# A change to a kernel

A Trainium2 kernel in raw Bass. Each change is traced through the code before it is run; then its result is given, and at the end why.

## The inputs

From the reference program:

~~~python
kernel_name = 'mk_decoder_postln_d1_seqx_r4_cb35d7'
~~~

The reference program's inputs, by name, type and shape:

~~~text
x: float32 [4, 1024, 256]
ctx_1024: float32 [4, 64, 256]
L0_attn_W_in: float32 [512, 256]
L0_attn_conv_w: float32 [256, 1, 5]
L0_attn_conv_b: float32 [256]
L0_attn_a_param: float32 [256]
L0_attn_W_out: float32 [256, 256]
L0_attn_ln_w: float32 [256]
L0_attn_ln_b: float32 [256]
L0_xattn_Wq: float32 [256, 256]
L0_xattn_Wk: float32 [256, 256]
L0_xattn_Wv: float32 [256, 256]
L0_xattn_gru_wih: float32 [768, 256]
L0_xattn_gru_whh: float32 [768, 256]
L0_xattn_gru_bih: float32 [768]
L0_xattn_gru_bhh: float32 [768]
L0_xattn_slot_norm_w: float32 [256]
L0_xattn_input_norm_w: float32 [256]
L0_ffn_gate_w: float32 [8, 256]
L0_ffn_expert_w: float32 [8, 256, 256]
~~~

## The kernel

This version passes the check below. Parts that the changes do not touch are left out, as marked.

~~~python
from contextlib import ExitStack
import concourse.bass as bass
from concourse import mybir
ALU = mybir.AluOpType
ACT = mybir.ActivationFunctionType
F32 = mybir.dt.float32
F32R = mybir.dt.float32r
I32 = mybir.dt.int32
AX_X = mybir.AxisListType.X
P = 128
BANK = 512
EPS_LN = 1e-5
EPS_RMS = 1e-6
EPS_ATTN = 1e-6
B = 4
ITERS = 3
RSQRT_SEED = 0x5F3759DF
PASSES = ((0, 0), (1, 0), (0, 1))
def decoder_layer(nc, x, xT, ctxT, vecs, w_inT, w_outT, wq, wkT, wvT, wihT, whhT, gateT, expertT,
                  lnw, lnb, ident_in, order_in, out, x1_dram):
    TOK, D = x.shape
    M = ctxT.shape[1] // B
    T = TOK // B
    C = D // P
    J = T // BANK
    TJ = BANK // P
    NT = T // P
    G3 = wihT.shape[1]
    E = gateT.shape[1]
# ... lines 30 to 34 left out
    U = J * C
    SCALE = float(D) ** -0.5
    ROW = D + 2
    REGION = P + TOK
    NS = E + 1
    CW = P + NS
    NTL = TOK // P + E - 1
    TG = 3
    NG = NTL // TG
# ... lines 44 to 50 left out
    rows = nc.dram_tensor("sorted_rows", (E * REGION + P, ROW), F32, kind="Internal").ap()
# ... lines 52 to 55 left out
    with root:
        def space(stack, side=None):
            def sb(name, shape, dt=F32):
                return stack.enter_context(nc.sbuf_tensor(name, shape, dt, side=side))
            return sb
        def sem(name):
            return root.enter_context(nc.semaphore(name))
        sb = space(root)
        psum = root.enter_context(nc.psum_tensor("psum", [P, 8, BANK], F32))
        slots = [sb("slots_hi", [P, C, B, T], F32R), sb("slots_lo", [P, C, B, T], F32R)]
        full = sb("slots_full", [P, C, B, T])
# ... lines 67 to 72 stand in the diff
        order = sb("order", [P, E])
        epsc = sb("epsc", [P, 3])
        consts_in, consts_set = sem("consts_in"), sem("consts_set")
        s_hi, s_lo, sq_done, ssum_done = sem("s_hi"), sem("s_lo"), sem("sq_done"), sem("ssum_done")
        def col(c, i):
            return vec[:, c, i:i + 1]
        def rsqrt_steps(eng, link, v, y, t, eps):
            link(eng.tensor_scalar(v, v, eps, None, ALU.add))
            link(eng.tensor_scalar(t.bitcast(I32), v.bitcast(I32), 1, None, ALU.logical_shift_right))
            link(eng.tensor_scalar(y.bitcast(I32), t.bitcast(I32), -1, RSQRT_SEED, ALU.mult, ALU.add))
            for _ in range(3):
# ... lines 84 to 94 left out
        w1_in = sem("w1_in")
        pad_set, pad_saved = sem("pad_set"), sem("pad_saved")
        pad = gru[:, 2 * B - 1, 0:ROW]
        x_in = [sem(f"x_in_{i}") for i in range(2)]
        xt_in = sem("xt_in")
        gate_mm, val_mm, gate_ev, val_ev = sem("gate_mm"), sem("val_mm"), sem("gate_ev"), sem("val_ev")
        tap_act, tap_pool, conv = sem("tap_act"), sem("tap_pool"), sem("conv")
        gated, scanned = sem("gated"), sem("scanned")
        out_mm, res_done, xb_done = sem("out_mm"), sem("res_done"), sem("xb_done")
        bn1, agg1, bn2, agg2, mul_done, add_done = (
            sem("bn1"), sem("agg1"), sem("bn2"), sem("agg2"), sem("mul_done"), sem("add_done"))
        ln_ln, ln_rs, ln_nm, n1_done, n2_done = (
            sem("ln_ln"), sem("ln_rs"), sem("ln_nm"), sem("n1_done"), sem("n2_done"))
        x1_saved, x1_T, x1_ev = sem("x1_saved"), sem("x1_T"), sem("x1_ev")
        ctx_in, w2_in, w4_in = sem("ctx_in"), sem("w2_in"), sem("w4_in")
        ctx_sq, ctx_ms, ctx_ln, ctx_rs, ctx_n = (
            sem("ctx_sq"), sem("ctx_ms"), sem("ctx_ln"), sem("ctx_rs"), sem("ctx_n"))
        k_mm, k_ev, v_mm, v_ev = sem("k_mm"), sem("k_ev"), sem("v_mm"), sem("v_ev")
        fold_mm, fold_ev, fold_hi, fold_lo = sem("fold_mm"), sem("fold_ev"), sem("fold_hi"), sem("fold_lo")
        vp_mm, vp_hi, vp_lo, wh_hi, wh_lo = sem("vp_mm"), sem("vp_hi"), sem("vp_lo"), sem("wh_hi"), sem("wh_lo")
        bias_set, fold_zero = sem("bias_set"), sem("fold_zero")
# ... lines 116 to 143 left out
        gat = sbg("gathered", [P, 4 * TG, ROW])
# ... lines 145 to 181 left out
        with nc.Block() as block:
            @block.sync
            def _(sp):
# ... lines 185 to 228 left out
            def _(act):
# ... lines 230 to 342 left out
            def _(pool):
# ... lines 344 to 398 left out
            def _(pe):
# ... lines 400 to 486 left out
            def _(dve):
# ... lines 488 to 561 left out
                def second(b):
                    for j in range(J):
# ... lines 564 to 567 left out
                        dve.wait_ge(n1_done, NT * b + TJ * (j + 1))
# ... lines 569 to 571 left out
                        dve.tensor_tensor(part, part, xt[:, tiles(j), :], ALU.add).then_inc(add_done, 1)
# ... lines 573 to 606 left out
        prep.close()
        p1.close()
        score_mm, topped, exped, inverted = sem("score_mm"), sem("topped"), sem("exped"), sem("inverted")
        stack_hi, stack_lo, d_mm, d_ln, d_rd = sem("stack_hi"), sem("stack_lo"), sem("d_mm"), sem("d_ln"), sem("d_rd")
        attn_done, at_hi, at_lo = sem("attn_done"), sem("at_hi"), sem("at_lo")
        r_mm, hn_mm, xn_mm, z_mm = sem("r_mm"), sem("hn_mm"), sem("xn_mm"), sem("z_mm")
        r_act, z_act, n_act, t_dve, t2_dve = sem("r_act"), sem("z_act"), sem("n_act"), sem("t_dve"), sem("t2_dve")
        d_pool, e_dve, s_dve = sem("d_pool"), sem("e_dve"), sem("s_dve")
        ss_hi, ss_lo, ss_mm, ss_ln, rstd_done = (
            sem("ss_hi"), sem("ss_lo"), sem("ss_mm"), sem("ss_ln"), sem("rstd_done"))
# ... lines 617 to 629 stand in the diff
            sem("var_done"), sem("ln_done"), sem("rs_done"), sem("nm_done"), sem("idx_done"), sem("out_ready"))
        out_saved = [sem(f"out_saved_{r}") for r in range(4)]
        late = ExitStack()
# ... lines 633 to 639 stand in the diff
        cum4 = [sbl(f"cum4_{i}", [P, E, TJ + 1]) for i in range(2)]
        late.close()
        tmp = ExitStack()
        sb4 = space(tmp)
# ... lines 644 to 654 left out
        ones_f = sb4("ones_f", [P, P])
# ... lines 656 to 660 left out
        reset8 = sb4("reset8", [P, E, NT + 1])
        reset4 = sb4("reset4", [P, E, TJ + 1])
# ... lines 663 to 668 left out
        PAIRS = ITERS * 2
        QU = 2 * U
        NB = 2 * J
# ... lines 672 to 688 stand in the diff
        def row_slot(n):
            return n % (3 * NT)
        def table(r, w):
# ... lines 692 to 698 left out
        t_base, t_off, t_dup = (gru[:, 7, i * NTL:(i + 1) * NTL].bitcast(I32) for i in range(1, 4))
# ... lines 700 to 711 left out
        def block_of(i):
            return i // J, blk(i % J)
# ... lines 714 to 716 left out
            return t[:].rearrange("p (j n) -> p j n", j=J)
        with nc.Block() as block:
            @block.sync
# ... lines 720 to 727 stand in the diff
                sp.wait_ge(ss_mm, NB * PAIRS)
                sp.wait_ge(ss_lo, NB * PAIRS)
                sp.wait_ge(ssum_done, NB * PAIRS)
                for i in range(NB + 2):
                    load_x1(i)
                sp.wait_ge(tile_mm, 2 * NT)
                sp.dma_start(ew, chunks(expertT)).then_inc(ew_in, 16)
# ... lines 735 to 748 stand in the diff
                def mean_squares(f, m):
                    n = NB * f + m
                    h, j = m // J, m % J
                    pe.wait_ge(ss_lo, n + 1)
                    if m == 0 and f > 0:
                        pe.wait_ge(d_ln, f)
                    for d in range(2):
                        last = pe.matmul(psum[:, S_B + j, :], mean_h[h][:], ssp[d][:, n % 2, :],
# ... lines 757 to 762 stand in the diff
                    for j in range(J):
                        todo = [(h, c, w, d) for h in range(2) for c in range(C) for w, d in PASSES]
                        for i, (h, c, w, d) in enumerate(todo):
# ... lines 766 to 769 left out
                def sums(f):
                    pe.wait_ge(stack_lo, f + 1)
                    for j in range(J):
                        for d in range(2):
                            last = pe.matmul(psum[:, S_B + j, :], ones_h[:], stack[d][:, blk(j)],
                                             start=d == 0, stop=d == 1)
# ... lines 776 to 782 stand in the diff
                def token_tile(n):
                    b, i = n // NT, n // TJ
# ... lines 785 to 804 stand in the diff
                        last = pe.matmul(psum[:, BANK_OF[n], c * CW:(c + 1) * CW], full[:, c, b, tok_cols],
                                         eyeg[:, c, :], start=True, stop=True)
                    last.then_inc(tile_mm, 1)
# ... lines 808 to 820 stand in the diff
                    h, j, c = place(q)
                    b, u = seq(k, h), QU * k + q
                    between = between or {}
                    def hidden(gate):
                        return [(wh[w][:, i, gate * D + c * P:gate * D + (c + 1) * P], slots[d][:, i, b, blk(j)])
                                for i in range(C) for w, d in PASSES]
                    def update(gate):
                        return [(vp[w][:, b, gate * D + c * P:gate * D + (c + 1) * P],
                                 at[(2 * k + h) % 3][:, blk(j)]) for w in range(2)]
                    def run(bank, pairs, start=True, stop=True):
                        for i, (w, d) in enumerate(pairs):
                            last = pe.matmul(psum[:, bank, :], w, d, start=start and i == 0,
                                             stop=stop and i == len(pairs) - 1)
                        return last
                    if u > 1:
                        pe.wait_ge(r_act, u - 1)
                    run(R_B + u % 2, hidden(0), stop=False)
                    if q % U == 0:
                        pe.wait_ge(at_lo, 2 * k + h + 1)
                    run(R_B + u % 2, update(0), start=False).then_inc(r_mm, 1)
                    if "R" in between:
                        between["R"]()
                    if u > 0:
                        pe.wait_ge(t_dve, u)
                    run(HN_B, hidden(2)).then_inc(hn_mm, 1)
                    if "HN" in between:
                        between["HN"]()
                    if u > 0:
                        pe.wait_ge(t2_dve, u)
                    run(XN_B, update(2)).then_inc(xn_mm, 1)
                    if "XN" in between:
                        between["XN"]()
                    if u > 1:
# ... lines 854 to 862 stand in the diff
                        last = pe.transpose(psum[:, i % 2, c * P:(c + 1) * P],
                                            gat[:, i % (4 * TG), c * P:(c + 1) * P], ident[:])
                    last.then_inc(turn_mm, 1)
                def expert(i):
# ... lines 867 to 869 left out
                    off = pe.value_load(t_off[0:1, i:i + 1], min_val=0, max_val=(E - 1) * D)
                    for c in range(C):
                        last = pe.matmul(psum[:, 2 + i % 6, 0:D], wT[:, i % TG, c, :], ew[:, c, bass.ds(off, D)],
# ... lines 873 to 878 left out
                for m in range(NB):
                    mean_squares(0, m)
                scores(0)
                sums(0)
                mean_squares(1, 0)
                mean_squares(1, 1)
                def first_squares(f):
                    mean_squares(f, 0)
                    mean_squares(f, 1)
# ... lines 888 to 921 stand in the diff
                turn(1)
                for i in range(NTL):
                    expert(i)
# ... lines 925 to 927 left out
            def _(act):
# ... lines 929 to 934 left out
                def rms(f):
# ... lines 936 to 939 left out
                    act.activation(pair_banks(inv), psum[:, S_B:S_B + J, :], ACT.Ln,
                                   bias=epsc[:, 0:1]).then_inc(ss_ln, 1)
                    act.wait_ge(ss_ln, f + 1)
# ... lines 943 to 947 left out
                def normaliser(f):
                    act.wait_ge(d_mm, f + 1)
                    act.preload_act_table_set("natural_log_exp_and_others")
                    act.activation(pair_banks(inv), psum[:, S_B:S_B + J, :], ACT.Ln,
                                   bias=epsc[:, 1:2]).then_inc(d_ln, 1)
                    act.wait_ge(d_ln, f + 1)
                    act.activation(inv[:], inv[:], ACT.Exp, scale=-1.0).then_inc(d_rd, 1)
                def r_gate(k, q):
                    c, u = q % C, QU * k + q
                    act.wait_ge(r_mm, u + 1)
                    if u > 2:
                        act.wait_ge(s_dve, u - 2)
                    act.activation(X(u), psum[:, R_B + u % 2, :], ACT.Sigmoid,
                                   bias=brz[:, c, 0:1]).then_inc(r_act, 1)
# ... lines 962 to 965 left out
                def z_gate(k, q):
                    c, u = q % C, QU * k + q
                    act.wait_ge(z_mm, u + 1)
                    if u > 2:
                        act.wait_ge(s_dve, u - 2)
                    act.activation(Z(u), psum[:, Z_B + u % 2, :], ACT.Sigmoid,
                                   bias=brz[:, c, 1:2]).then_inc(z_act, 1)
                def squares(k, m):
                    h, j = m // J, m % J
                    act.wait_ge(s_dve, QU * k + C * (m + 1))
                    act.wait_ge(ssum_done, NB * (k + 2) + m)
                    act.activation(sqb[:], full[:, :, seq(k, h), blk(j)], ACT.Square).then_inc(sq_done, 1)
                def row(n):
                    act.wait_ge(score_ev, n + 1)
                    if n >= 3 * NT:
                        act.wait_ge(row_out[0], 16 * NT)
                    wide = psum[:, BANK_OF[n], 0:C * CW].rearrange("p (c w) -> p c w", c=C)[:, :, 0:P]
                    act.activation(rowb[:, row_slot(n), 0:D].rearrange("p (c w) -> p c w", c=C), wide, ACT.Identity,
                                   bias=scs[:, n, E:E + 1]).then_inc(row_ev, 1)
                def row_square(n):
                    act.wait_ge(row_ev, n + 1)
                    if n > 0:
                        act.wait_ge(sq_ev, n)
                    act.activation(junk[:], rowb[:, row_slot(n), 0:D], ACT.Square,
                                   accum_out=ssq[:, n:n + 1]).then_inc(sq_ev, 1)
# ... lines 991 to 1020 left out
                for k in range(LAST):
                    later, prev = k + 2 < PAIRS, k > 0
# ... lines 1023 to 1050 left out
                    if later:
# ... lines 1052 to 1057 left out
                    z_gate(k, 6)
                    if later:
                        squares(k, 2)
# ... lines 1061 to 1077 stand in the diff
                        row_square(second)
                    if third is not None:
                        row(third)
                    z_gate(LAST, q)
                    if third is not None:
                        row_square(third)
                    if fourth is not None:
                        row(fourth)
                        row_square(fourth)
# ... lines 1087 to 1103 left out
            def _(pool):
                def difference(k, q):
                    h, j, c = place(q)
                    u = QU * k + q
                    pool.wait_ge(n_act, u + 1)
                    if u > 1:
                        pool.wait_ge(e_dve, u - 1)
                    pool.tensor_tensor(DF(u), full[:, c, seq(k, h), blk(j)], X(u), ALU.subtract).then_inc(d_pool, 1)
                def add_squares(k, m):
# ... lines 1113 to 1116 left out
                    pool.tensor_tensor(square_sum(f, m), sqb[:, 0, :], sqb[:, 1, :], ALU.add).then_inc(ssum_done, 1)
# ... lines 1118 to 1125 left out
                def add_x1(i):
                    b, cols = block_of(i)
                    pool.wait_ge(x1_in3[i % 2], 16 * (i // 2 + 1))
                    pool.wait_ge(s_dve, UL - QU + C * (i + 1))
                    pool.tensor_tensor(full[:, :, b, cols], full[:, :, b, cols], x1b[:, i % 2],
                                       ALU.add).then_inc(w_add, 1)
                def send_row(n, g):
                    pool.wait_ge(dest_set, g + 1)
                    pool.wait_ge(side_set, 2 * (g + 1))
                    pool.wait_ge(row_ev, n + 1)
                    pool.indirect_dma_start(rows[:], bass.IndirectOffsetOnAxis(dest[:, n:n + 1], 0),
                                            rowb[:, row_slot(n), :], None, bounds_check=E * REGION - 1,
                                            oob_is_err=False).then_inc(row_out[g], 16)
# ... lines 1139 to 1154 left out
                pool.memset(ones_f[:], 1.0).then_inc(rc_set, 1)
                pool.memset(reset8[:], 1.0).then_inc(rc_set, 1)
                pool.memset(reset4[:], 1.0).then_inc(rc_set, 1)
                pool.wait_ge(rc_set, 9)
                pool.tensor_scalar(tri[:], tri[:], 0.0, None, ALU.is_ge).then_inc(rc_set, 1)
                pool.memset(reset8[:, :, 0:1], 0.0).then_inc(rc_set, 1)
                pool.memset(reset4[:, :, 0:1], 0.0).then_inc(rc_set, 1)
# ... lines 1162 to 1164 left out
                for k in range(LAST):
                    later, prev = k + 2 < PAIRS, 0 < k
# ... lines 1167 to 1170 left out
                    difference(k, 1)
                    if prev:
                        low(k - 1, 3, 1)
                    for m in range(3):
                        difference(k, 2 * m + 2)
                        if later:
                            add_squares(k, m)
                            low(k, m, 0)
                        difference(k, 2 * m + 3)
                        if later:
# ... lines 1181 to 1211 stand in the diff
                    pool.wait_ge(out_saved[r], 16 * TG * len(range(r, NG, 4)))
            @block.vector
            def _(dve):
# ... lines 1215 to 1236 left out
                def attention(f):
# ... lines 1238 to 1241 left out
                    for h in range(2):
# ... lines 1243 to 1249 left out
                        dve.tensor_tensor(a[other, :], sc[mine, :], a[mine, :].bitcast(F32),
                                          ALU.subtract).then_inc(at_lo, 1)
                def hidden_part(k, q):
                    c, u = q % C, QU * k + q
                    dve.wait_ge(r_act, u + 1)
                    dve.wait_ge(hn_mm, u + 1)
                    dve.scalar_tensor_tensor(out=X(u), in0=psum[:, HN_B, :], scalar=col(c, V_BHH + 2), in1=X(u),
                                             op0=ALU.add, op1=ALU.mult).then_inc(t_dve, 1)
                def input_part(k, q):
                    u = QU * k + q
                    dve.wait_ge(t_dve, u + 1)
                    dve.wait_ge(xn_mm, u + 1)
                    dve.tensor_tensor(X(u), psum[:, XN_B, :], X(u), ALU.add).then_inc(t2_dve, 1)
                def candidate(k, q):
                    hidden_part(k, q)
                    input_part(k, q)
                def mix(k, q):
# ... lines 1267 to 1272 left out
                    dve.tensor_tensor(full[:, c, seq(k, h), blk(j)], X(u), Z(u), ALU.add).then_inc(s_dve, 1)
                def high(k, m):
                    h, j = m // J, m % J
                    dve.wait_ge(s_dve, QU * k + C * (m + 1))
                    dve.tensor_copy(slots[0][:, :, seq(k, h), blk(j)],
                                    full[:, :, seq(k, h), blk(j)]).then_inc(s_hi, 1)
                def settle(k, q):
                    mix(k, q)
                    if q % C == C - 1 and k + 2 < PAIRS:
                        high(k, q // C)
                def gate_centre():
                    dve.wait_ge(g_mean, 1)
                    gm = psum[:, S_B, 0:E].rearrange("p (a n) -> p a n", a=1).broadcast_to([P, C, E])
                    dve.tensor_tensor(eyeg[:, :, P:P + E], eyeg[:, :, P:P + E], gm, ALU.subtract).then_inc(g_set, 1)
                def score(n):
                    dve.wait_ge(tile_mm, n + 1)
                    halves = psum[:, BANK_OF[n], 0:C * CW].rearrange("p (c w) -> p w c", c=C)[:, P:CW, :]
                    dve.reduce_sum(scs[:, n, :], halves, AX_X).then_inc(score_ev, 1)
                def choose(g):
                    t0, n = GROUPS[g]
                    link = Chain(dve, route, 7 * g)
                    points, r, v = scs[:, t0:t0 + n, 0:E], rt[:, 0:n, :], mx[:, 0, 0:n]
                    h1, c1 = hot(g), cum(g)
                    def each(a):
                        return a.rearrange("p (t n) -> p t n", n=1).broadcast_to([P, n, E])
                    ranked = order[:].rearrange("p (t n) -> p t n", t=1).broadcast_to([P, n, E])
                    dve.wait_ge(score_ev, t0 + n)
                    link(dve.reduce_max(v, points, AX_X))
                    link(dve.tensor_tensor(r, points, each(v), ALU.is_ge))
                    link(dve.tensor_tensor(r, r, ranked, ALU.mult))
                    link(dve.reduce_max(v, r, AX_X))
                    link(dve.tensor_tensor(h1[:, :, 1:1 + n].rearrange("p e t -> p t e"), r, each(v), ALU.is_equal))
                    if g == 0:
                        dve.wait_ge(rc_set, 14)
# ... lines 1307 to 1313 stand in the diff
                    t0, n = GROUPS[g]
                    v = rt[:].rearrange("p t e -> p (t e)")[:, 0:E * n].rearrange("p (e t) -> p e t", e=E)
                    dve.wait_ge(rank_mm, g + 1)
                    dve.tensor_tensor(v, rank_rows(g), hot(g)[:, :, 1:1 + n], ALU.mult).then_inc(dest_step, 1)
                    dve.wait_ge(dest_step, 2 * g + 1)
                    dve.reduce_sum(mx[:, 1, 0:n], v.rearrange("p e t -> p t e"), AX_X).then_inc(dest_step, 1)
                    dve.wait_ge(dest_step, 2 * g + 2)
                    dve.tensor_copy(dest[:, t0:t0 + n], mx[:, 1, 0:n]).then_inc(dest_set, 1)
# ... lines 1322 to 1333 stand in the diff
                    dve.wait_ge(s_dve, UL + QU - C + c + 1)
                    dve.tensor_tensor(full[:, c, b, cols], full[:, c, b, cols], x1b[:, 1, c, :],
                                      ALU.add).then_inc(w_last, 1)
                def add_ident(c):
                    dve.wait_ge(ew_in, 16)
                    part = ew[:, c].rearrange("p (e d) -> p e d", d=D)[:, :, c * P:(c + 1) * P]
                    eye = ident[:].rearrange("p (a n) -> p a n", a=1).broadcast_to([P, E, P])
                    dve.scalar_tensor_tensor(out=part, in0=eye, scalar=2.0, in1=part, op0=ALU.mult,
                                             op1=ALU.add).then_inc(ew_id, 1)
                def tile_table():
# ... lines 1344 to 1349 left out
                    dve.wait_ge(cnt_mm, 1)
# ... lines 1351 to 1369 left out
                    dve.tensor_scalar(t_base, t_first, float(P), None, ALU.add).then_inc(base_set, 1)
# ... lines 1371 to 1381 left out
                def variance(g):
                    dve.wait_ge(agg, TG * (g + 1))
                    dve.tensor_tensor(mv3[:, g % 2, :, 1], mv3[:, g % 2, :, 1], ring_part(g, D),
                                      ALU.add).then_inc(var_done, 1)
                def out_index(g):
                    if g >= 4:
                        dve.wait_ge(out_saved[g % 4], 16 * TG * (g // 4))
                    dve.tensor_tensor(oidx[:, g % 4, :], ring_part(g, D + 1).bitcast(I32),
                                      t_dup[:, TG * g:TG * (g + 1)], ALU.add).then_inc(idx_done, 1)
# ... lines 1391 to 1405 left out
                for k in range(LAST):
                    later, prev = k + 2 < PAIRS, k > 0
                    candidate(k, 0)
                    if k > 0:
                        settle(k - 1, QU - 1)
                    candidate(k, 1)
                    settle(k, 0)
                    if prev:
# ... lines 1414 to 1419 stand in the diff
                    if later:
                        ss_low(k + 2, 0)
                    candidate(k, 4)
                    weights(k + 1)
                    settle(k, 3)
                    candidate(k, 5)
                    settle(k, 4)
                    if later:
                        ss_low(k + 2, 1)
# ... lines 1429 to 1512 stand in the diff
                        statistics(i)
                    variance(g)
                    out_index(g)
                    offset(g)
        tmp.close()
        p2.close()
_NAMES = ['x', 'xT', 'ctxT', 'vecs', 'w_inT', 'w_outT', 'wq', 'wkT', 'wvT', 'wihT', 'whhT', 'gateT', 'expertT',
          'lnw', 'lnb', 'ident', 'order']
def kernel(x, ctx_1024, L0_attn_W_in, L0_attn_conv_w, L0_attn_conv_b, L0_attn_a_param, L0_attn_W_out, L0_attn_ln_w,
# ... lines 1522 to 1530 left out
    rows = x_.reshape(-1, d)
# ... lines 1532 to 1560 left out
~~~

## The check

Each version is built for the chip and then run in the instruction-level simulator with its race detector on. The run must end, and the outputs must be finite and agree with the reference within bounds. A version can fail by a data race, a semaphore race, a deadlock, NaN or inf, wrong values, a read of memory that it has not written, or a refusal by the build. The simulator fills memory that was never written with NaN and refuses most reads of bytes that still belong to an earlier tile. The race detector takes semaphore waits and drains, with what follows from them, as order. Queue order serves between TensorE's matmuls and transposes, except in the row-tile case below; on another engine it does not order a compute instruction's write after an earlier compute instruction's read, whatever the distance. It also counts as data races, when nothing orders them, two engines on one PSUM bank and 32-partition quadrant, reads included; two matmuls from different row tiles of one tiling mode into one bank and quadrant; and two Pool instructions in which different Q7 cores both read or both write the same 16 partitions, the cores being counted from each operand's start partition. A wait on an engine's compute instruction covers its earlier compute instructions. Most reads of SBUF or PSUM bytes last written under another tensor's name are refused, padding included.

## Change 1, to the kernel above

~~~diff
--- before.py
+++ after.py
@@ -67,6 +67,9 @@
         gru = sb("gru", [P, 2 * B, BANK])
         vec = sb("vec", [P, C, NV])
         ident = sb("ident", [P, P])
+        over_means = ExitStack()
+        scs = space(over_means)("token_scores", [P, B * NT, NS])
+        over_means.close()
         mean_h = [sb(f"mean_half{h}", [P, P], F32R) for h in range(2)]
         ones_h = sb("ones_halves", [P, P], F32R)
         mean_f = sb("mean_f", [P, P])
@@ -617,13 +620,14 @@
         rc_set, gw_in, eye_set, g_mean, g_set = (
             sem("rc_set"), sem("gw_in"), sem("eye_set"), sem("g_mean"), sem("g_set"))
         x1_in3 = [sem(f"x1_in3_{r}") for r in range(2)]
-        w_add, w_last, ew_in, ew_id = sem("w_add"), sem("w_last"), sem("ew_in"), sem("ew_id")
+        w_add, w_mid, w_last, ew_in, ew_id = sem("w_add"), sem("w_mid"), sem("w_last"), sem("ew_in"), sem("ew_id")
         tile_mm, score_ev, row_ev, sq_ev = sem("tile_mm"), sem("score_ev"), sem("row_ev"), sem("sq_ev")
         route, rank_mm, dest_step, dest_set, side_set = (
             sem("route"), sem("rank_mm"), sem("dest_step"), sem("dest_set"), sem("side_set"))
-        row_out = [sem(f"row_out_{g}") for g in range(5)]
+        row_out = [sem(f"row_out_{g}") for g in range(6)]
         cnt_mm, tab, base_set, more_set = sem("cnt_mm"), sem("tab"), sem("base_set"), sem("more_set")
         gat_in = [sem(f"gat_in_{r}") for r in range(4)]
+        gat_first = [sem(f"gat_first_{i}") for i in range(3)]
         turn_mm, turn_ev, y_mm, bn_done, agg = (
             sem("turn_mm"), sem("turn_ev"), sem("y_mm"), sem("bn_done"), sem("agg"))
         var_done, ln_done, rs_done, nm_done, idx_done, out_ready = (
@@ -633,7 +637,6 @@
         sbl = space(late)
         rowb = sbl("row_block", [P, 3 * NT, ROW])
         x1b = sbl("x1_block", [P, 2, C, BANK])
-        scs = sbl("token_scores", [P, B * NT, NS])
         hot8 = [sbl(f"hot8_{i}", [P, E, NT + 1]) for i in range(2)]
         cum8 = [sbl(f"cum8_{i}", [P, E, NT + 1]) for i in range(2)]
         hot4 = [sbl(f"hot4_{i}", [P, E, TJ + 1]) for i in range(2)]
@@ -672,17 +675,19 @@
         LAST = PAIRS - 1
         UL = QU * LAST
         ew = full[:, :, 0:2, :].rearrange("p c b t -> p c (b t)")
-        GROUPS = ((0, NT), (NT, NT), (2 * NT, NT), (3 * NT, TJ), (3 * NT + TJ, TJ))
+        GROUPS = ((0, NT), (NT, NT), (2 * NT, TJ), (2 * NT + TJ, TJ), (3 * NT, TJ), (3 * NT + TJ, TJ))
         NGRP = len(GROUPS)
-        BANK_OF = (6, 7, 6, 7, 6, 7, 6, 7, 6, 7, 6, 6, 7, 6, 7, 6, 7, 6, 6, 7, 6, 7, 6, 7, 7, 0, 1, 2, 5, 7, 0, 1)
-        BEFORE = (None, None, 0, 1, 2, 3, 4, 5, 6, 7, 8, 10, None, 11, 12, 13, 14, 15, 17, None, 18, 19, 20, 21, 23,
-                  None, None, None, None, 24, 25, 26)
-        RANK_B = (7, 7, 6, 4, 6)
+        BANK_OF = (6, 7, 6, 7, 6, 7, 6, 7, 7, 6, 7, 6, 7, 6, 7, 6, 6, 7, 6, 7, 7, 6, 7, 6, 6, 7, 6, 7, 0, 1, 2, 5)
+        BEFORE = (None, None, 0, 1, 2, 3, 4, 5, 7, None, 8, 9, 10, 11, 12, 13, 15, None, 16, 17, 19, None, 20, 21,
+                  23, None, 24, 25, None, None, None, None)
+        DEST_BEFORE = {9: 1, 17: 3, 21: 5, 25: 7}
+        RANK_B = (6, 7, 6, 7, 4, 6)
+        RANK_BEFORE = (7, 15, 19, 23, None, 27)
         CNT_B = 3
         def hot(g):
-            return hot8[g % 2] if g < 3 else hot4[g % 2]
+            return hot8[g] if g < 2 else hot4[g % 2]
         def cum(g):
-            return cum8[g % 2] if g < 3 else cum4[g % 2]
+            return cum8[g] if g < 2 else cum4[g % 2]
         def rank_rows(g):
             n = GROUPS[g][1]
             return psum[:, RANK_B[g], 0:E * n].rearrange("p (e t) -> p e t", e=E)
@@ -720,8 +725,10 @@
             def _(sp):
                 def load_x1(i):
                     b, cols = block_of(i)
-                    if i >= 2:
+                    if 2 <= i < 5:
                         sp.wait_ge(w_add, i - 1)
+                    if i >= 5:
+                        sp.wait_ge(w_mid, i - 4)
                     sp.dma_start(x1b[:, i % 2], x1_f[:, :, b, cols]).then_inc(x1_in3[i % 2], 16)
                 sp.wait_ge(rc_set, 9)
                 sp.dma_start(eyeg[:, :, P:P + E], chunks(gateT)).then_inc(gw_in, 16)
@@ -735,14 +742,19 @@
                 for i in range(NB + 2, 2 * NB):
                     load_x1(i)
                 sp.wait_ge(base_set, 1)
+                def row_of(i):
+                    return sp.value_load(t_base[0:1, i:i + 1], min_val=0, max_val=E * REGION)
+                first_rows = [row_of(i) for i in range(TG)]
                 for g, (_, n) in enumerate(GROUPS):
                     sp.wait_ge(row_out[g], 16 * n)
-                for g in range(NG):
+                for i in range(TG):
+                    sp.dma_start(gat[:, i, :], rows[bass.ds(first_rows[i], P), :]).then_inc(gat_first[i], 16)
+                for g in range(1, NG):
                     if g >= 4:
                         sp.wait_ge(turn_mm, TG * (g - 3))
                         sp.wait_ge(idx_done, g - 3)
                     for i in range(TG * g, TG * (g + 1)):
-                        at_row = sp.value_load(t_base[0:1, i:i + 1], min_val=0, max_val=E * REGION)
+                        at_row = row_of(i)
                         sp.dma_start(gat[:, i % (4 * TG), :], rows[bass.ds(at_row, P), :]).then_inc(gat_in[g % 4], 16)
             @block.tensor
             def _(pe):
@@ -757,6 +769,8 @@
                                          start=h == 0 and d == 0, stop=h == 1 and d == 1)
                     last.then_inc(ss_mm, 1)
                 def scores(f):
+                    if f == 1:
+                        pe.wait_ge(g_set, 1)
                     pe.wait_ge(s_hi, NB * f + NB)
                     pe.wait_ge(s_lo, NB * f + NB)
                     pe.wait_ge(ss_ln, f + 1)
@@ -776,7 +790,7 @@
                     last.then_inc(d_mm, 1)
                 def gate_mean():
                     pe.wait_ge(gw_in, 16)
-                    pe.wait_ge(d_ln, PAIRS)
+                    pe.wait_ge(ss_ln, 2)
                     for c in range(C):
                         last = pe.matmul(psum[:, S_B, 0:E], mean_f[:], eyeg[:, c, P:P + E], start=c == 0, stop=c == C - 1)
                     last.then_inc(g_mean, 1)
@@ -785,20 +799,24 @@
                     if n == 0:
                         pe.wait_ge(g_set, 1)
                         pe.wait_ge(eye_set, C)
-                    if i < 2 * B - 1:
+                    if i < 3:
                         pe.wait_ge(w_add, i + 1)
+                    elif i < 2 * B - 1:
+                        pe.wait_ge(w_mid, i - 2)
                     else:
                         pe.wait_ge(w_last, C)
                     if BEFORE[n] is not None:
                         pe.wait_ge(score_ev, BEFORE[n] + 1)
                         pe.wait_ge(row_ev, BEFORE[n] + 1)
-                    if n in (12, 19):
-                        pe.wait_ge(dest_step, 1 if n == 12 else 3)
-                    if n in (25, 26):
-                        pe.wait_ge(r_act, UL + QU - 26 + n)
-                    if n == 27:
+                    if n in DEST_BEFORE:
+                        pe.wait_ge(dest_step, DEST_BEFORE[n])
+                    if n < 2:
+                        pe.wait_ge(d_ln, PAIRS)
+                    if n in (28, 29):
+                        pe.wait_ge(r_act, UL + QU - 29 + n)
+                    if n == 30:
                         pe.wait_ge(z_act, UL + QU - 1)
-                    if n == 28:
+                    if n == 31:
                         pe.wait_ge(t2_dve, UL + QU)
                     tok_cols = slice((n % NT) * P, (n % NT + 1) * P)
                     for c in range(C):
@@ -808,13 +826,11 @@
                 def ranks(g):
                     n = GROUPS[g][1]
                     pe.wait_ge(route, 7 * (g + 1))
-                    if g < 3:
-                        pe.wait_ge(score_ev, (10, 17, 23)[g])
-                        pe.wait_ge(row_ev, (10, 17, 23)[g])
-                    if g == 3:
+                    if g == 4:
                         pe.wait_ge(t_dve, UL + QU)
-                    if g == 4:
-                        pe.wait_ge(dest_step, 5)
+                    else:
+                        pe.wait_ge(score_ev, RANK_BEFORE[g])
+                        pe.wait_ge(row_ev, RANK_BEFORE[g])
                     pe.matmul(rank_rows(g), tri[:], hot(g)[:, :, 1:1 + n], start=True, stop=False)
                     pe.matmul(rank_rows(g), ones_f[:], cum(g)[:, :, 0:n], start=False, stop=True).then_inc(rank_mm, 1)
                 def unit(k, q, between=None):
@@ -854,9 +870,11 @@
                         pe.wait_ge(z_act, u - 1)
                     run(Z_B + u % 2, hidden(1) + update(1)).then_inc(z_mm, 1)
                 def turn(i):
-                    if i % TG == 0:
-                        g = i // TG
-                        pe.wait_ge(gat_in[g % 4], 16 * TG * (g // 4 + 1))
+                    g = i // TG
+                    if g == 0:
+                        pe.wait_ge(gat_first[i], 16)
+                    elif i % TG == 0:
+                        pe.wait_ge(gat_in[g % 4], 16 * TG * (g // 4 + (g % 4 > 0)))
                     if i > 1:
                         pe.wait_ge(turn_ev, i - 1)
                     for c in range(C):
@@ -888,34 +906,38 @@
                 for k in range(LAST):
                     unit(k, 0)
                     unit(k, 1, {"XN": lambda: mean_squares(k + 1, 2)})
-                    unit(k, 2, {"R": lambda: mean_squares(k + 1, 3)})
+                    unit(k, 2, {"R": lambda: mean_squares(k + 1, 3), "XN": lambda: None if k else gate_mean()})
                     scores(k + 1)
                     unit(k, 3)
                     unit(k, 4)
                     unit(k, 5, {"XN": lambda: sums(k + 1)})
                     unit(k, 6)
-                    unit(k, 7, {"R": (lambda: first_squares(k + 2)) if k + 2 < PAIRS else gate_mean})
-                unit(LAST, 0, {"R": lambda: token_tile(0), "HN": lambda: token_tile(1), "XN": lambda: token_tile(2)})
+                    if k + 2 < PAIRS:
+                        unit(k, 7, {"R": lambda: first_squares(k + 2)})
+                def tile(n):
+                    return lambda: token_tile(n)
+                unit(LAST - 1, 7, {"R": tile(0), "HN": tile(1), "XN": tile(2)})
                 token_tile(3)
-                unit(LAST, 1, {"R": lambda: token_tile(4), "HN": lambda: token_tile(5), "XN": lambda: token_tile(6)})
+                unit(LAST, 0, {"R": tile(4), "HN": tile(5), "XN": tile(6)})
                 token_tile(7)
-                unit(LAST, 2, {"R": lambda: token_tile(8), "HN": lambda: token_tile(9), "XN": lambda: token_tile(10)})
-                ranks(0)
-                unit(LAST, 3, {"R": lambda: token_tile(11), "HN": lambda: token_tile(12), "XN": lambda: token_tile(13)})
+                unit(LAST, 1, {"HN": lambda: ranks(0), "XN": tile(8)})
+                token_tile(9)
+                token_tile(10)
+                unit(LAST, 2, {"R": tile(11), "HN": tile(12), "XN": tile(13)})
                 token_tile(14)
-                unit(LAST, 4, {"R": lambda: token_tile(15), "HN": lambda: token_tile(16), "XN": lambda: token_tile(17)})
-                ranks(1)
-                unit(LAST, 5, {"R": lambda: token_tile(18), "HN": lambda: token_tile(19)})
-                token_tile(20)
-                unit(LAST, 6, {"R": lambda: token_tile(21), "HN": lambda: token_tile(22), "XN": lambda: token_tile(23)})
-                unit(LAST, 7, {"HN": lambda: ranks(2), "XN": lambda: token_tile(24)})
-                for n in range(25, 4 * NT):
+                unit(LAST, 3, {"R": tile(15), "HN": lambda: ranks(1), "XN": tile(16)})
+                token_tile(17)
+                unit(LAST, 4, {"R": tile(18), "HN": tile(19)})
+                unit(LAST, 5, {"R": lambda: ranks(2), "HN": tile(20), "XN": tile(21)})
+                token_tile(22)
+                unit(LAST, 6, {"R": tile(23)})
+                unit(LAST, 7, {"R": lambda: ranks(3), "HN": tile(24), "XN": tile(25)})
+                for n in range(26, 4 * NT):
                     token_tile(n)
-                    if n == 27:
-                        ranks(3)
                 ranks(4)
+                ranks(5)
                 pe.wait_ge(z_act, UL + QU)
-                pe.matmul(psum[:, CNT_B, 0:E], ones_f[:], cum(4)[:, :, TJ], start=True, stop=True).then_inc(cnt_mm, 1)
+                pe.matmul(psum[:, CNT_B, 0:E], ones_f[:], cum(5)[:, :, TJ], start=True, stop=True).then_inc(cnt_mm, 1)
                 pe.wait_ge(more_set, 1)
                 pe.wait_ge(ew_id, C)
                 turn(0)
@@ -1061,17 +1083,26 @@
                     r_gate(k, 7)
                     if later:
                         ss_high(k + 2, 2)
+                    else:
+                        act.wait_ge(d_mm, PAIRS)
+                        act.wait_ge(at_lo, 2 * PAIRS)
+                        row(0)
+                        row_square(0)
                     n_gate(k, 7)
+                    if not later:
+                        row(1)
                     z_gate(k, 7)
-                act.wait_ge(d_mm, PAIRS)
-                act.wait_ge(at_lo, 2 * PAIRS)
+                row_square(1)
+                row(2)
+                row_square(2)
                 for q, (first, second, third, fourth) in enumerate((
-                        (0, 1, 2, 3), (4, 5, 6, 7), (8, 9, 10, None), (11, 12, 13, 14), (15, 16, 17, None),
-                        (18, 19, None, 20), (21, 22, 23, None), (None, None, 24, None))):
+                        (3, 4, 5, 6), (7, None, 8, None), (9, 10, 11, 12), (13, 14, 15, 16),
+                        (17, 18, None, 19), (None, None, None, 20), (21, 22, 23, None), (None, None, None, 24))):
                     r_gate(LAST, q)
                     if first is not None:
                         row(first)
-                        row(second)
+                        if second is not None:
+                            row(second)
                         row_square(first)
                     n_gate(LAST, q)
                     if second is not None:
@@ -1181,31 +1212,14 @@
                             low(k, m, 1)
                         else:
                             add_x1(m)
+                group_of = [g for g, (_, n) in enumerate(GROUPS) for _ in range(n)]
                 difference(LAST, 0)
-                add_x1(3)
-                difference(LAST, 1)
-                difference(LAST, 2)
-                add_x1(4)
-                difference(LAST, 3)
-                for n in range(0, 3):
-                    send_row(n, 0)
-                difference(LAST, 4)
-                add_x1(5)
-                send_row(3, 0)
-                send_row(4, 0)
-                difference(LAST, 5)
-                for n in range(5, 8):
-                    send_row(n, 0)
-                difference(LAST, 6)
-                add_x1(6)
-                send_row(8, 1)
-                send_row(9, 1)
-                difference(LAST, 7)
-                for n in range(10, 16):
-                    send_row(n, 1)
-                for g in range(2, NGRP):
-                    for n in range(GROUPS[g][0], GROUPS[g][0] + GROUPS[g][1]):
-                        send_row(n, g)
+                sent = 0
+                for q, n in ((1, 1), (2, 4), (3, 4), (4, 4), (5, 4), (6, 4), (7, 11)):
+                    difference(LAST, q)
+                    for i in range(sent, sent + n):
+                        send_row(i, group_of[i])
+                    sent = sent + n
                 for i in range(NTL):
                     send_out(i)
                 for r in range(4):
@@ -1307,7 +1321,7 @@
                         link(dve.tensor_scalar(h1[:, :, 0], region[:], 1.0 / P, None, ALU.mult))
                     else:
                         link(dve.tensor_copy(h1[:, :, 0], cum(g - 1)[:, :, GROUPS[g - 1][1]]))
-                    flat = [a.rearrange("p e t -> p (e t)") for a in (c1[:], (reset8 if g < 3 else reset4)[:], h1[:])]
+                    flat = [a.rearrange("p e t -> p (e t)") for a in (c1[:], (reset8 if g < 2 else reset4)[:], h1[:])]
                     link(dve.tensor_tensor_scan(out=flat[0], data0=flat[1], data1=flat[2], initial=0.0,
                                                 op0=ALU.mult, op1=ALU.add))
                 def destinations(g):
@@ -1322,12 +1336,18 @@
                 def side(g):
                     t0, n = GROUPS[g]
                     s0 = row_slot(t0)
-                    if g >= 3:
+                    if g >= 4:
                         dve.wait_ge(row_out[0], 16 * NT)
                     dve.tensor_copy(rowb[:, s0:s0 + n, D + 1].bitcast(I32), tok[:, t0:t0 + n]).then_inc(side_set, 1)
                     dve.wait_ge(sq_ev, t0 + n)
                     dve.tensor_scalar(rowb[:, s0:s0 + n, D], ssq[:, t0:t0 + n], EPS_LN / D, EPS_LN * EPS_LN,
                                       ALU.mult, ALU.add).then_inc(side_set, 1)
+                def add_x1(i):
+                    b, cols = block_of(i)
+                    dve.wait_ge(x1_in3[i % 2], 16 * (i // 2 + 1))
+                    dve.wait_ge(s_dve, UL - QU + C * (i + 1))
+                    dve.tensor_tensor(full[:, :, b, cols], full[:, :, b, cols], x1b[:, i % 2],
+                                      ALU.add).then_inc(w_mid, 1)
                 def add_last(c):
                     b, cols = block_of(2 * B - 1)
                     dve.wait_ge(x1_in3[1], 64)
@@ -1414,6 +1434,8 @@
                         ss_low(k + 1, 3)
                     candidate(k, 2)
                     settle(k, 1)
+                    if k == 0:
+                        gate_centre()
                     tops(k + 1)
                     candidate(k, 3)
                     settle(k, 2)
@@ -1429,84 +1451,94 @@
                     candidate(k, 6)
                     settle(k, 5)
                     attention(k + 1)
-                    candidate(k, 7)
-                    settle(k, 6)
                     if later:
+                        candidate(k, 7)
+                        settle(k, 6)
                         ss_low(k + 2, 2)
-                gate_centre()
+                hidden_part(LAST - 1, 7)
                 score(0)
+                input_part(LAST - 1, 7)
+                score(1)
+                settle(LAST - 1, 6)
+                score(2)
                 hidden_part(LAST, 0)
-                score(1)
-                input_part(LAST, 0)
-                settle(LAST - 1, QU - 1)
-                score(2)
                 score(3)
                 score(4)
-                hidden_part(LAST, 1)
+                input_part(LAST, 0)
+                settle(LAST - 1, 7)
+                add_x1(3)
                 score(5)
-                input_part(LAST, 1)
-                settle(LAST, 0)
                 score(6)
                 score(7)
                 choose(0)
+                hidden_part(LAST, 1)
+                side(0)
+                destinations(0)
+                input_part(LAST, 1)
+                settle(LAST, 0)
                 score(8)
+                score(9)
                 hidden_part(LAST, 2)
-                score(9)
+                score(10)
+                score(11)
                 input_part(LAST, 2)
                 settle(LAST, 1)
-                score(10)
-                side(0)
-                destinations(0)
-                score(11)
-                hidden_part(LAST, 3)
+                add_x1(4)
                 score(12)
-                input_part(LAST, 3)
-                settle(LAST, 2)
                 score(13)
                 score(14)
                 score(15)
+                choose(1)
+                hidden_part(LAST, 3)
+                destinations(1)
+                input_part(LAST, 3)
+                settle(LAST, 2)
+                side(1)
+                score(16)
+                score(17)
                 hidden_part(LAST, 4)
-                score(16)
+                score(18)
                 input_part(LAST, 4)
-                choose(1)
                 settle(LAST, 3)
-                score(17)
-                side(1)
-                destinations(1)
-                score(18)
+                add_x1(5)
+                score(19)
+                choose(2)
                 hidden_part(LAST, 5)
-                score(19)
+                destinations(2)
                 input_part(LAST, 5)
                 settle(LAST, 4)
+                side(2)
                 score(20)
                 score(21)
+                score(22)
                 hidden_part(LAST, 6)
-                score(22)
+                score(23)
                 input_part(LAST, 6)
                 settle(LAST, 5)
-                score(23)
-                add_ident(0)
-                choose(2)
+                add_x1(6)
+                choose(3)
                 hidden_part(LAST, 7)
+                side(3)
+                destinations(3)
                 input_part(LAST, 7)
                 settle(LAST, 6)
-                side(2)
-                destinations(2)
                 add_last(0)
                 score(24)
+                score(25)
                 settle(LAST, 7)
                 add_last(1)
-                for n in range(25, 28):
-                    score(n)
-                choose(3)
+                score(26)
+                score(27)
+                choose(4)
                 for n in range(28, 32):
                     score(n)
-                choose(4)
-                side(3)
-                destinations(3)
+                choose(5)
                 side(4)
                 destinations(4)
+                side(5)
+                destinations(5)
                 tile_table()
+                add_ident(0)
                 add_ident(1)
                 for g in range(NG):
                     for i in range(TG * g, TG * (g + 1)):
~~~

### Trace

1. Hunks in diff order.
- `scs` leaves `late`; it now sits under `mean_h`/`ones_h` through `over_means`.
- Semaphores: `w_mid`, a sixth `row_out`, three `gat_first`.
- `late` loses `scs`, so `hot8`, `cum8`, `hot4`, `cum4` move down.
- GROUPS becomes 8,8,4,4,4,4; `BANK_OF`, `BEFORE`, `DEST_BEFORE`, `RANK_B`, `RANK_BEFORE`, `hot`/`cum` change.
- SP: `load_x1` waits; the first three gathers get their own semaphores.
- PE: `gate_mean` moves to unit(0,2); `scores(1)` waits `g_set`; tile, rank and turn waits and the schedule change.
- ACT: rows 0 to 2 start around unit (4,7); new row table.
- Pool: blocks 3 to 6 of `add_x1` go away; new send schedule.
- DVE: `add_x1(3..6)`, early `gate_centre`, new tail order.

2. Shapes. 32 tiles give NT=8, J=2, TJ=4; QU=8 gives C=2, D=256. `ew` has 2048 columns = E*D, so E=8, NS=9. PAIRS=6, LAST=5, UL=40, NTL=39, NG=13.

3. Does `scs` destroy live constants? It takes 32*9*4 = 1152 bytes: both `mean_h` (1024) and 128 bytes of `ones_h`; `mean_f` lies beyond. The last `mean_h` read is `mean_squares(5,3)` in unit(4,2), the last `ones_h` read `sums(5)` in unit(4,5). `score(0)` waits `tile_mm` 1, and tile 0 is issued in unit(4,7). A wait on a PE instruction covers earlier ones, so the writes are ordered. Every `scs` read follows `score_ev` for its tile. Closed.

4. Early gate mean. Bank S_B: `pe.wait_ge(ss_ln, 2)` follows the ACT read of pair 1's mean squares. `mean_f`'s product goes to bank 6, DVE reads it after `g_mean`, and `scores(1)` waits `g_set` before the bank is rewritten. `eyeg` comes from `gw_in`, and DVE rewrites it only after PE has read it. Could it deadlock? `gate_mean` stands before unit(0,2)'s `z_mm`, so `rms(1)` must stand before `z_gate(0,2)` on ACT. Those ACT lines are left out. `mean_squares(1,3)` is in the R gap of the same unit, so its input is ready in time. DVE reaches `gate_centre` after candidate(0,2), whose `xn_mm` 3 precedes the mean. Nothing printed closes a cycle; this stays the unseen part.

5. Banks 6 and 7. Tiles 0,1 wait `d_ln` 6, the last S_B read. Tile 2 (bank 6) waits tile 0, up to tile 7 waiting tile 5. `ranks(0)` on bank 6 waits 7 scores and rows, so tile 6 is out. Tile 8 on 7 waits tile 7; tile 9 on 6 waits `dest_step` 1. Tiles 10 to 15 wait 8 to 13. `ranks(1)` on 7 waits 15 (tile 14); tile 16 waits 15, tile 17 `dest_step` 3. `ranks(2)` on 6 waits 19 (tile 18); tile 20 waits 19, tile 21 step 5. `ranks(3)` on 7 waits 23 (tile 22); tile 24 waits 23, tile 25 step 7; 26 and 27 wait 24 and 25. `ranks(5)` on 6 waits 27 (tile 26). The Trainium skill's PSUM page makes any two engines on one bank and quadrant at once a collision, and each handover has a wait for its last readers.

6. Other banks. Tile 28 on bank 0 waits `r_act` 47 (u=46), tile 29 on bank 1 waits 48, tile 30 on bank 2 `z_act` 47, tile 31 on bank 5 `t2_dve` 48. `ranks(4)` on bank 4 waits `t_dve` 48. All match the last reader.

7. `x1b` slots. Loads 2,3,4 wait `w_add` 1,2,3; loads 5,6,7 wait `w_mid` 1,2,3, meaning adds 3,4,5. Each is the previous user of that slot. `add_x1(3)` waits `x1_in3[1]` 32 and `s_dve` 40, met by settle(4,7) just before. `add_x1(4)` wants 42 after settle(5,1), `add_x1(5)` 44 after settle(5,3), `add_x1(6)` 46 after settle(5,5). Tiles 12,16,20,24 wait `w_mid` 1,2,3,4. The `ew` load waits `tile_mm` 16, after tiles 0 to 15 have read batches 0 and 1. Closed.

8. Deadlock at the start of the tail. Tile 0 needs `w_add` 1, issued by Pool within k=4. r_gate(4,7) comes before `row(0)`; `hidden_part(4,7)` then `score(0)` need only that gate, tile 0 and `hn_mm` 40. Tile 2 waits row 0, but xn_mm 40 is already issued, so input_part, n_gate and row 1 go on. Tile 3 waits row 1. Tile 4 waits row 2, placed right after z_gate(4,7). Tile 5 waits row 3, after r_gate(5,0) and `score(3)`. Tile 6 waits row 4; both stand before the input part. Tile 7 waits row 5, after n_gate(5,0).

9. Middle. `ranks(0)` waits row 6, fourth in q=0, then DVE `side(0)` needs `sq_ev` 8, from row 7 before n_gate(5,1). Tile 11 waits row 9; tile 12 row 10, whose score follows hidden_part(5,2); tile 13 row 11, after n_gate(5,2). `ranks(1)` waits row 14; tile 16 waits row 15, third in q=3. `side(1)` wants `sq_ev` 16, after z_gate(5,3), whose `z_mm` follows tile 16; no loop.

10. End. Tile 20 waits row 19, fourth in q=4. Tile 22 waits row 20, after z_gate(5,5). `ranks(3)` waits row 22; tile 24 row 23, third in q=6. `side(3)` needs `sq_ev` 24, after z_gate(5,6). Tile 25 waits step 7 from `destinations(3)`, before input_part(5,7), and `xn_mm` 48 precedes it. `choose(4)` needs 28 scores and `w_last` is done. Closed.

11. Pool sends: cumulative 1,5,9,13,17,21,32. The tightest is row 20 (group 3) before difference(5,7): it needs `side(3)` and `destinations(3)`, after hidden_part(5,7). That needs r_gate(5,7) with `s_dve` 45 and settle(5,5) with difference(5,5), already issued. `difference(5,7)` is only needed by settle(5,7). Rows 24 and up wait `row_out[0]` 128, eight sends of group 0, exactly slots 0 to 7; `side(4)` does too.

12. Group buffers. `choose(4)` rewrites `hot4[0]`, read by `ranks(2)`; `destinations(2)` has waited `rank_mm` 3. `choose(5)` rewrites `hot4[1]` after `rank_mm` 4. `choose(3)` copies column 4 of `cum4[0]`, `choose(2)` column 8 of `cum8[1]`. The shared `rt`/`mx` reads are closed by `dest_step` and the chain's `route`. Final counts use `cum(5)`.

13. Gathers. Group 0 has one semaphore per tile. For ring 0, g=4 is the first increment and the factor is 1; g=1 gives 1, g=5 gives 2. All six `row_out` are awaited before any gather. Later readers of `gat` follow `agg`, hence PE's wait.

14. Overlay of `rowb`. `row(0)` now runs during unit(4,7), guarded by `d_mm` 6 and `at_lo` 12. Whether `at[0]`, still read there, lies under it is in left-out allocation lines. Nothing printed places it there.

15. Weighing. The printed waits form a complete, acyclic order. The riskiest new access is `scs` over `mean_h`/`ones_h`, closed by `dve.wait_ge(tile_mm, n + 1)`. The residual doubt is the unseen place of `rms(1)` and the overlay in step 14. The forecast is a pass.

Verdict before the run: it passes the check (chance of passing: 75 in 100).

### Result

The version passed the check. It also gave the right result on a Trainium2 chip.

## Why change 1 passed

A near version deadlocked:

~~~text
DeadlockException: Deadlock detected!
simulate(): machine quiescent with 48 timeline(s) still parked — deadlock:
  core 0 I-1265: parked on SemWait { wait: SyncWait { sync_type: semaphore, id: 202, ant_name: Some("tile_mm"), wait_mode: sem_ge_imm, wait_value: Some(16), wait_reg: None }, receive_overhead_ns: 0 }
  core 0 I-3412: parked on SemWait { wait: SyncWait { sync_type: semaphore, id: 204, ant_name: Some("row_ev"), wait_mode: sem_ge_imm, wait_value: Some(14), wait_reg: None }, receive_overhead_ns: 29 }
~~~

From that version to this one:

~~~diff
--- before.py
+++ after.py
@@ -926,6 +926,5 @@
                 unit(LAST, 2, {"R": tile(11), "HN": tile(12), "XN": tile(13)})
                 token_tile(14)
-                token_tile(15)
-                unit(LAST, 3, {"HN": lambda: ranks(1), "XN": tile(16)})
+                unit(LAST, 3, {"R": tile(15), "HN": lambda: ranks(1), "XN": tile(16)})
                 token_tile(17)
                 unit(LAST, 4, {"R": tile(18), "HN": tile(19)})
~~~

The easiest place to break is tile 15. `BEFORE[15]` is 13, so TensorE waits for `row_ev` 14, which comes from `row(13)`. ScalarE's table for q = 3 is `(13, 14, 15, 16)`, so `row(13)` stands behind `r_gate(LAST, 3)`. That gate waits for `r_mm` 44, produced by `run(R_B + u % 2, update(0), start=False).then_inc(r_mm, 1)` inside `unit(LAST, 3)`.

The line that keeps it right is `unit(LAST, 3, {"R": tile(15), ...})`: the "R" gap runs after that increment. The near version issued `token_tile(15)` before the unit. TensorE then waited for `row(13)`, ScalarE waited for `r_mm` 44, and the matmul that gives 44 stood behind the wait.

The message fits: I-3412 parked on `row_ev` 14 is likely tile 15's wait. I-1265 parked on `tile_mm` 16 is a follower, likely `score(15)` on VectorE or SP's `sp.wait_ge(tile_mm, 2 * NT)`. The message names neither engine.

The rule comes from the code: an in-order engine must issue the increment that a peer needs before it waits for that peer's later work.

The trace in hindsight. The forecast was right. Steps 8 to 10 decided it, by walking tile waits against the ScalarE table. The walk has a gap at the closest place: step 5 counted tile 15's bank wait (row 13), and step 9 went from tile 13 to `ranks(1)` without placing tiles 14 and 15 against their gates. Tile 14 is safe because row 12 follows `z_gate(LAST, 2)`, whose `z_mm` precedes the tile.

Steps 4 (place of `rms(1)`), 6 (the bank constants), 13 (later `gat` readers) and 14 (allocation under `rowb`) rested on left-out lines. The pass settles, for this run, the doubts in steps 4 and 14.

To carry over. When TensorE work that waits for another engine's evacuation is moved among units, place each moved wait against the gate that precedes that evacuation on the other engine. Check that TensorE issues the matmul feeding that gate before it reaches the wait.
